# A change to a kernel

A Trainium2 kernel in Tile for eight cores. Each change is traced through the code before it is run; then its result is given, and at the end why.

## The inputs

From the reference program:

~~~python
kernel_name = 'mk_flamingo_gated_d1_seqx_r4_60c537'
~~~

The reference program's inputs, by name, type and shape, before any split over the cores:

~~~text
x: bfloat16 [4, 512, 256]
ctx_512: bfloat16 [4, 512, 128]
g_xattn: bfloat16 [1]
g_ffn: bfloat16 [1]
L0_xattn_Wk: bfloat16 [256, 256]
L0_xattn_bk: bfloat16 [256]
L0_xattn_Wq: bfloat16 [256, 256]
L0_xattn_bq: bfloat16 [256]
L0_xattn_Wv: bfloat16 [256, 256]
L0_xattn_bv: bfloat16 [256]
L0_xattn_Wck: bfloat16 [128, 256]
L0_xattn_bck: bfloat16 [256]
L0_xattn_Wcq: bfloat16 [256, 256]
L0_xattn_bcq: bfloat16 [256]
L0_xattn_Wcv: bfloat16 [128, 256]
L0_xattn_bcv: bfloat16 [256]
L0_xattn_Wp: bfloat16 [256, 256]
L0_xattn_bp: bfloat16 [256]
L0_ffn_Wg: bfloat16 [256, 8]
L0_ffn_Ws1: bfloat16 [256, 512]
L0_ffn_Ws3: bfloat16 [256, 512]
L0_ffn_Ws2: bfloat16 [512, 256]
L0_ffn_We1: bfloat16 [8, 256, 512]
L0_ffn_We3: bfloat16 [8, 256, 512]
L0_ffn_We2: bfloat16 [8, 512, 256]
~~~

## The kernel

This version passes the check below.

~~~python
from contextlib import ExitStack
import concourse.bass as bass
import concourse.tile as tile
from concourse import dve_ops, mybir
from concourse.expressions import RuntimeValue
from concourse.libnrt import ArmIdentity, TRN2_NUM_CORES_PER_NODE, get_dma_mask_from_physical
from concourse.masks import make_identity
BF = mybir.dt.bfloat16
HF = mybir.dt.float16
F32 = mybir.dt.float32
I32 = mybir.dt.int32
AF = mybir.ActivationFunctionType
OP = mybir.AluOpType
AX = mybir.AxisListType
ds = bass.ds
EPS = 1e-5
def input_shard_spec():
    return {
        "x": (("core_a", "core_b"), None, None),
        "ctx_512": (("core_a", "core_b"), None, None),
    }
def kernel(tc, ins, outs):
    nc = tc.nc
    x, ctx = ins["x"][:], ins["ctx_512"][:]
    out = outs[0][:]
    pid = nc.partition_id()
    par = pid % 2
    W = {k.replace("L0_xattn_", "").replace("L0_ffn_", ""): v[:] for k, v in ins.items()}
    with (
        tc.sbuf_pool(name="const", bufs=1) as cp,
        tc.sbuf_pool(name="work", bufs=1) as wp,
        tc.sbuf_pool(name="rot", bufs=3) as rp,
    ):
        def ctile(shape, dt, name):
            return cp.tile(shape, dt, name=name)
        stack = ExitStack()
        stack.enter_context(tc.manual_schedule())
        ppool = ExitStack()
        pp = ppool.enter_context(tc.psum_pool(name="ps", bufs=1))
        def big(shape, dt, name):
            return pp.tile(shape, dt, name=name, tag="big", bufs=3)
        xs = ctile([128, 4, 256], BF, "xs")
        xv = x[0].rearrange("(j p) d -> p j d", p=128)
        cs = ctile([128, 4, 128], BF, "cs")
        nc.sync.dma_start(out=xs[:, 0:2], in_=xv[:, 0:2])
        nc.scalar.dma_start(out=xs[:, 2:4], in_=xv[:, 2:4])
        nc.sync.dma_start(out=cs[:], in_=ctx[0].rearrange("(j p) d -> p j d", p=128))
        def loadw(name, kt, n, eng):
            t = ctile([128, kt, n], BF, "w" + name)
            eng.dma_start(out=t[:], in_=W[name].rearrange("(k p) n -> p k n", p=128))
            return t
        wck = loadw("Wck", 1, 256, nc.scalar)
        wcv = loadw("Wcv", 1, 256, nc.scalar)
        wcq = loadw("Wcq", 2, 256, nc.sync)
        wq = loadw("Wq", 2, 256, nc.sync)
        wk = loadw("Wk", 2, 256, nc.sync)
        wv = loadw("Wv", 2, 256, nc.sync)
        xo = ctile([128, 2, 256], BF, "xo")
        nc.sync.dma_start(out=xo[:], in_=x[0].rearrange("(q p t) d -> t p q d", q=2, t=2)[ds(par, 1)].rearrange("t p q d -> (t p) q d"))
        wpj = loadw("Wp", 2, 256, nc.sync)
        wg = loadw("Wg", 2, 8, nc.sync)
        w1, w3, w2 = [None] * 9, [None] * 9, [None] * 9
        for e in range(9):
            if e == 0:
                s1, s3, s2 = W["Ws1"], W["Ws3"], W["Ws2"]
            else:
                s1, s3, s2 = W["We1"][e - 1], W["We3"][e - 1], W["We2"][e - 1]
            w1[e] = ctile([128, 2, 512], BF, f"w1_{e}")
            w3[e] = ctile([128, 2, 512], BF, f"w3_{e}")
            w2[e] = ctile([128, 4, 256], BF, f"w2_{e}")
            nc.sync.dma_start(out=w1[e][:], in_=s1.rearrange("(k p) n -> p k n", p=128))
            nc.sync.dma_start(out=w3[e][:], in_=s3.rearrange("(k p) n -> p k n", p=128))
            nc.sync.dma_start(out=w2[e][:], in_=s2.rearrange("(k p) n -> p k n", p=128))
        wz = ctile([128, 512], HF, "wz")
        nc.vector.memset(wz[:], 0.0)
        epst = ctile([128, 1], F32, "epst")
        nc.vector.memset(epst[:], EPS)
        dume = ctile([128, 1], F32, "dume")
        nc.scalar.activation(dume[:], epst[:], AF.Exp)
        mhalf = ctile([128, 4], F32, "mhalf")
        nc.vector.memset(mhalf[:], -0.5)
        ones_row = ctile([1, 256], HF, "ones_row")
        nc.vector.memset(ones_row[:], 1.0)
        identb = ctile([128, 128], BF, "identb")
        ident = ctile([128, 128], HF, "ident")
        for t in (identb, ident):
            nc.gpsimd.memset(t[:], 0.0)
            nc.gpsimd.affine_select(out=t[:], in_=t[:], compare_op=OP.not_equal, fill=1.0, base=0, pattern=[[-1, 128]], channel_multiplier=1)
        pm_i = ctile([128, 2], I32, "pm_i")
        nc.gpsimd.iota(pm_i[:], pattern=[[0, 2]], base=0, channel_multiplier=1)
        qcol = ctile([128, 2, 2], BF, "qcol")
        for i, n in enumerate(["bcq", "bq"]):
            nc.gpsimd.dma_start(out=qcol[:, i], in_=W[n].rearrange("(m p) -> p m", p=128), allow_slow_non_contiguous=True)
        va = wp.tile([128, 4, 16, 17], HF, name="va")
        vca = wp.tile([128, 4, 16, 17], HF, name="vca")
        nc.gpsimd.memset(vca[:, :, :, 16:17], 1.0)
        nc.gpsimd.memset(va[:, :, :, 16:17], 1.0)
        warm = pp.tile([128, 512], F32, name="warm", tag="acc1")
        def keep_warm(n):
            for _ in range(n):
                nc.tensor.matmul(warm[:], wz[:, 0:128], wz[:], start=True, stop=True)
        keep_warm(8)
        def ln_stats(src, n, tagp, tiles=False, wp=wp):
            st = wp.tile([128, n, 6], F32, name=tagp + "st")
            mv = wp.tile([128, n, 2], F32, name=tagp + "mv")
            ve = wp.tile([128, n], F32, name=tagp + "ve")
            rs = wp.tile([128, n], F32, name=tagp + "rs")
            for j in range(n):
                nc.vector.bn_stats(st[:, j], src[j] if tiles else src[:, j])
            for j in range(n):
                nc.vector.bn_aggr(mv[:, j], st[:, j])
            nc.vector.tensor_scalar(ve[:], mv[:, :, 1], EPS, None, op0=OP.add)
            nc.gpsimd.tensor_tensor(rs[:], ve[:], mhalf[:, 0:n], op=OP.pow)
            return mv, rs
        def ln_apply(dst, src, j, mv, rs, eng):
            eng.tensor_scalar(dst[:, j], src[:, j], mv[:, j, 0:1], rs[:, j:j + 1], op0=OP.subtract, op1=OP.mult)
        xn = wp.tile([128, 4, 256], HF, name="xn")
        xnT = wp.tile([128, 2, 4, 128], HF, name="xnT")
        cT = wp.tile([128, 4, 128], BF, name="cT")
        kT = wp.tile([128, 2, 512], HF, name="kT")
        kcT = wp.tile([128, 2, 512], HF, name="kcT")
        qm = wp.tile([128, 2, 2, 256], HF, name="qm")
        qcm = wp.tile([128, 2, 2, 256], HF, name="qcm")
        tpc = big([128, 4, 128], BF, "tpc")
        for j in range(4):
            nc.tensor.transpose(tpc[:, j], cs[:, j], identb[:])
        keep_warm(2)
        nc.scalar.copy(cT[:], tpc[:])
        pkc = big([128, 2, 512], F32, "pkc")
        for m in range(2):
            nc.tensor.matmul(pkc[:, m], wck[:, 0, 128 * m:128 * m + 128], cT[:].rearrange("p j t -> p (j t)"), start=True, stop=True)
        pmb = ctile([128, 2], I32, "pmb")
        nc.vector.tensor_scalar(pmb[:], pm_i[:], 4, 1, op0=OP.logical_shift_right, op1=OP.bitwise_and)
        pm = ctile([128, 2], F32, "pm")
        nc.vector.tensor_scalar(pm[:, 0:1], pmb[:, 0:1], 0.0, None, op0=OP.is_equal)
        nc.vector.tensor_scalar(pm[:, 1:2], pmb[:, 1:2], 1.0, None, op0=OP.is_equal)
        mv1, rs1 = ln_stats(xs, 4, "a")
        tri = ctile([128, 128], BF, "tri")
        nc.gpsimd.memset(tri[:], 1.0)
        nc.gpsimd.affine_select(out=tri[:], in_=tri[:], compare_op=OP.is_ge, fill=0.0, base=0, pattern=[[1, 128]], channel_multiplier=-1)
        mask = tri[:].rearrange("k (q t) -> k t q", t=2)[:, ds(par, 1), :]
        podd = {kb: [wp.tile([128, 2, 2, 256], BF, name=f"pod{kb}{i}") for i in range(2)] for kb in (1, 3)}
        for kb in (1, 3):
            for i in range(2):
                nc.gpsimd.memset(podd[kb][i][:, :, :, 64 * kb - 64:64 * kb], 0.0)
        ustr = ctile([128, 128], HF, "ustr")
        nc.gpsimd.memset(ustr[:], 1.0)
        nc.gpsimd.affine_select(out=ustr[:], in_=ustr[:], compare_op=OP.is_gt, fill=0.0, base=0, pattern=[[1, 128]], channel_multiplier=-1)
        ones_sq = ctile([128, 128], HF, "ones_sq")
        nc.gpsimd.memset(ones_sq[:], 1.0)
        iotaf = ctile([128, 513], HF, "iotaf")
        nc.gpsimd.iota(iotaf[:], pattern=[[1, 513]], base=0, channel_multiplier=0, allow_small_or_imprecise_dtypes=True)
        iota8 = ctile([128, 8], F32, "iota8")
        nc.gpsimd.iota(iota8[:], pattern=[[1, 8]], base=0, channel_multiplier=0, allow_small_or_imprecise_dtypes=True)
        ones8 = ctile([128, 8], F32, "ones8")
        nc.gpsimd.memset(ones8[:], 1.0)
        gcol = ctile([128, 2], BF, "gcol")
        nc.gpsimd.dma_start(out=gcol[:, 0:1], in_=W["g_xattn"].unsqueeze(0).to_broadcast([128, 1]), allow_slow_non_contiguous=True)
        nc.gpsimd.dma_start(out=gcol[:, 1:2], in_=W["g_ffn"].unsqueeze(0).to_broadcast([128, 1]), allow_slow_non_contiguous=True)
        bcol = ctile([128, 2, 2], BF, "bcol")
        for i, n in enumerate(["bv", "bcv"]):
            nc.gpsimd.dma_start(out=bcol[:, i, :], in_=W[n].rearrange("(m p) -> p m", p=128), allow_slow_non_contiguous=True)
        bprow = ctile([1, 256], BF, "bprow")
        nc.gpsimd.dma_start(out=bprow[:], in_=W["bp"].unsqueeze(0))
        nc.scalar.copy(kcT[:], pkc[:])
        pvc = big([128, 4, 256], F32, "pvc")
        for j in range(4):
            nc.tensor.matmul(pvc[:, j], cT[:, j], wcv[:, 0], start=True, stop=True)
        keep_warm(2)
        for j in range(4):
            ln_apply(xn, xs, j, mv1, rs1, nc.vector)
        for jj in range(2):
            tpx = pp.tile([128, 2, 2, 128], HF, name="tpx0", tag="acc0") if jj == 0 else big([128, 2, 2, 128], HF, "tpx1")
            for j in range(2):
                for k in range(2):
                    nc.tensor.transpose(tpx[:, k, j], xn[:, 2 * jj + j, 128 * k:128 * k + 128], ident[:])
            (nc.vector.tensor_copy if jj == 1 else nc.scalar.copy)(xnT[:, :, 2 * jj:2 * jj + 2], tpx[:])
        nc.scalar.copy(vca[:, 0:2, :, 0:16], pvc[:, 0:2].rearrange("p j (h d) -> p j h d", h=16))
        nc.scalar.copy(vca[:, 2:4, :, 0:16], pvc[:, 2:4].rearrange("p j (h d) -> p j h d", h=16))
        def qmm(w, bi, m, p):
            for k in range(2):
                nc.tensor.matmul(p, w[:, k, 128 * m:128 * m + 128], xnT[:, k].rearrange("p j (i t) -> p t (j i)", t=2)[:, ds(par, 1), :], start=(k == 0), stop=(k == 1))
        def qevac(dst, bi, m, p):
            nc.vector.scalar_tensor_tensor(dst[:, :, m], p.unsqueeze(1).to_broadcast([128, 2, 256]), qcolf[:, bi, m:m + 1], pm[:].unsqueeze(2).to_broadcast([128, 2, 256]), op0=OP.add, op1=OP.mult)
        qcolf = ctile([128, 2, 2], F32, "qcolf")
        nc.vector.tensor_copy(qcolf[:], qcol[:])
        pqc = big([128, 2, 512], F32, "pqc")
        for m in range(2):
            qmm(wcq, 0, m, pqc[:, m, 0:256])
        pqs = pp.tile([128, 2, 256], F32, name="pqs", tag="acc1")
        for m in range(2):
            qmm(wq, 1, m, pqs[:, m])
        for m in range(2):
            qevac(qcm, 0, m, pqc[:, m, 0:256])
        tg = ctile([128, 2], F32, "tg")
        def kmm(m, k, p):
            nc.tensor.matmul(p, wk[:, k, 128 * m:128 * m + 128], xnT[:, k].rearrange("p j t -> p (j t)"), start=(k == 0), stop=(k == 1))
        pk0 = big([128, 512], F32, "pk0")
        for k in range(2):
            kmm(0, k, pk0[:])
        nc.scalar.copy(kT[:, 0], pk0[:])
        late = {}
        def kproj1(k):
            if k == 0:
                late["k"] = pp.tile([128, 512], F32, name="pk1", tag="acc1")
            kmm(1, k, late["k"][:])
            if k == 1:
                nc.vector.tensor_copy(kT[:, 1], late["k"][:])
        def vproj(j):
            if j % 2 == 0:
                late["v"] = pp.tile([128, 2, 256], F32, name="pv", tag="acc1")
            p = late["v"]
            for k in range(2):
                nc.tensor.matmul(p[:, j % 2], xnT[:, k, j], wv[:, k], start=(k == 0), stop=(k == 1))
            if j % 2:
                nc.vector.tensor_copy(va[:, j - 1:j + 1, :, 0:16], p[:].rearrange("p j (h d) -> p j h d", h=16))
        for m in range(2):
            qevac(qm, 1, m, pqs[:, m])
        hooks = {i: [] for i in range(33)}
        for j in range(4):
            hooks[j].append(lambda j=j: vproj(j))
        for k in range(2):
            hooks[17 + k].append(lambda k=k: kproj1(k))
        cni = wp.tile([1, 8], I32, name="cni")
        ofi = wp.tile([1, 8], I32, name="ofi")
        def shape_loader(eng, strides):
            nm = eng.engine.name
            regs = [eng.alloc_register(f"cnt{nm}{i}") for i in range(8)]
            const = {}
            for v in (1, 2, *strides):
                if v and v not in const:
                    const[v] = eng.alloc_register(f"k{v}{nm}")
                    eng.reg_mov(const[v], v)
            one = (const[1], const[1])
            sh = [[eng.shape_register(8 * k + i) for i in range(8)] for k in range(len(strides))]
            def load(i):
                eng.load(regs[i:i + 4], cni[0:1, i:i + 4])
                for k, st in enumerate(strides):
                    row = (const[st], const[2]) if st else one
                    eng.move_shape(sh[k][i:i + 4], [[(const[1], r), row, one, one] for r in regs[i:i + 4]])
            return *sh, load
        psh, pload = shape_loader(nc.tensor, (0,))
        vsh, vsh2, vload = shape_loader(nc.vector, (256, 260))
        ash, ash2, aload = shape_loader(nc.scalar, (256, 260))
        aofr = [nc.scalar.alloc_register(f"yoff{i}") for i in range(8)]
        aof = [RuntimeValue.of_register_unchecked(r, min_val=0, max_val=512) for r in aofr]
        aof7r = nc.vector.alloc_register("yoff7v")
        aof7 = RuntimeValue.of_register_unchecked(aof7r, min_val=0, max_val=512)
        lmin = wp.tile([1, 1], F32, name="lmin")
        flag = wp.tile([1, 1], I32, name="flag")
        okg = wp.tile([128, 64], F32, name="okg")
        okl = wp.tile([128, 64], F32, name="okl")
        okh = wp.tile([128, 64], HF, name="okh")
        state = {}
        def ffn(po, big, close_psum, scope, sp, mine, fast):
            x1 = sp.tile([128, 2, 256], F32, name="x1")
            xn2 = sp.tile([128, 2, 256], HF, name="xn2")
            xT2 = sp.tile([128, 2, 256], HF, name="xT2")
            mv2, rs2 = ln_stats([po[0][:], po[1][:]], 2, "b", True, sp)
            tx = [big([128, 2, 128], HF, f"tx{i}") for i in range(2)]
            nb2 = sp.tile([128, 1], F32, name="nb2")
            nc.vector.scalar_tensor_tensor(nb2[:], mv2[:, 1, 0:1], -1.0, rs2[:, 1:2], op0=OP.mult, op1=OP.mult)
            nc.vector.tensor_scalar(xn2[:, 0], po[0][:], mv2[:, 0, 0:1], rs2[:, 0:1], op0=OP.subtract, op1=OP.mult)
            nc.scalar.activation(xn2[:, 1], po[1][:], AF.Identity, scale=rs2[:, 1:2], bias=nb2[:])
            for qt in range(2):
                for k in range(2):
                    nc.tensor.transpose(tx[qt][:, k], xn2[:, qt, 128 * k:128 * k + 128], ident[:])
            nc.vector.tensor_copy(xT2[:, :, 0:128], tx[0][:])
            nc.scalar.copy(xT2[:, :, 128:256], tx[1][:])
            pg = big([128, 2, 8], F32, "pg")
            for qt in range(2):
                for k in range(2):
                    nc.tensor.matmul(pg[:, qt], xT2[:, k, 128 * qt:128 * qt + 128], wg[:, k], start=(k == 0), stop=(k == 1))
            for qt in range(2):
                nc.scalar.copy(x1[:, qt], po[qt][:])
            lg = sp.tile([128, 2, 8], F32, name="lg")
            t8 = sp.tile([128, 2, 8], F32, name="t8")
            ix = sp.tile([128, 2, 8], mybir.dt.uint32, name="ix")
            oh = sp.tile([128, 2, 2, 8], HF, name="oh")
            mk = sp.tile([128, 2, 8], HF, name="mk")
            rm = sp.tile([128, 2, 8], F32, name="rm")
            nc.vector.tensor_copy(lg[:], pg[:])
            for qt in range(2):
                nc.vector.max(t8[:, qt], lg[:, qt])
            for qt in range(2):
                nc.vector.max_index(ix[:, qt], t8[:, qt], lg[:, qt])
            nc.vector.tensor_tensor(oh[:], ix[:, :, 0:2].unsqueeze(3).to_broadcast([128, 2, 2, 8]), iota8[:].unsqueeze(1).unsqueeze(1).to_broadcast([128, 2, 2, 8]), op=OP.is_equal)
            nc.vector.tensor_tensor(mk[:], oh[:, :, 0], oh[:, :, 1], op=OP.add)
            close_psum()
            pm_ = scope.enter_context(tc.psum_pool(name="psm", bufs=1, reuse_waits="tile"))
            def bank(shape, dt, name, tag, bufs=1):
                return pm_.tile(shape, dt, name=name, tag=tag, bufs=bufs)
            def gate_up(e, xg, c2, sr):
                p1 = bank([128, 2, 256], F32, "p1", "p1", 2)
                p3 = bank([128, 2, 256], F32, "p3", "p3", 2)
                dyn = (lambda ap: ap) if sr is None else (lambda ap: ap.shape_from_register(sr))
                for p, w in ((p1, w1[e]), (p3, w3[e])):
                    for ci in range(2):
                        c = 2 * c2 + ci
                        for k in range(2):
                            nc.tensor.matmul(dyn(p[:, ci]), w[:, k, 128 * c:128 * c + 128], dyn(xg[:, k]), start=(k == 0), stop=(k == 1), skip_group_check=True)
                return p1, p3
            def act_mul(e, c2, p1, p3, h):
                st = rp.tile([128, 2, 260], F32, name="s", bufs=3)
                s = st[:, :, 0:256]
                ho = h[:, 2 * c2:2 * c2 + 2]
                if e == 0:
                    nc.scalar.activation(s, p1[:], AF.Silu)
                    nc.vector.tensor_tensor(ho, s, p3[:], op=OP.mult)
                else:
                    v = vsh[e - 1]
                    nc.scalar.activation(s.shape_from_register(ash2[e - 1]), p1[:].shape_from_register(ash[e - 1]), AF.Silu)
                    nc.vector.custom_op(dve_ops.TENSOR_MUL_SAT, out=ho.shape_from_register(v), in0=p3[:].shape_from_register(v), in1=s.shape_from_register(vsh2[e - 1]), s0=3.0e38, s1=-3.0e38)
            oneh, xgs, hs = {}, {}, {}
            def onehot(e):
                if e >= 8:
                    return
                P = oneh[e] = rp.tile([128, 2, 256], BF, name="ohe", bufs=4)
                for qt in range(2):
                    nc.vector.tensor_scalar(P[:, qt], iotaf[:, 1:257], rm[:, qt, e:e + 1], None, op0=OP.is_equal)
            def gather(e):
                if e >= 8:
                    return
                p = bank([128, 2, 256], F32, "pxg", "xg", 2)
                P = oneh.pop(e)
                for k in range(2):
                    for qt in range(2):
                        nc.tensor.matmul(p[:, k].shape_from_register(psh[e]), xn2[:, qt, 128 * k:128 * k + 128], P[:, qt].shape_from_register(psh[e]), start=(qt == 0), stop=(qt == 1), skip_group_check=True)
                xgs[e] = p
            def xg_evac(e):
                if e >= 8:
                    return
                p = xgs[e]
                xg = xgs[e] = rp.tile([128, 2, 256], BF, name="xg", bufs=4)
                nc.vector.tensor_copy(xg[:].shape_from_register(vsh[e]), p[:].shape_from_register(vsh[e]))
            h0 = sp.tile([128, 4, 256], HF, name="h0")
            g0 = gate_up(0, xT2, 0, None)
            rk = bank([128, 88], F32, "rk", "xg", 2)
            nc.tensor.matmul(rk[:, 0:8], ustr[:], mk[:, 0], start=True, stop=True)
            nc.tensor.matmul(rk[:, 8:16], ustr[:], mk[:, 1], start=True, stop=False)
            nc.tensor.matmul(rk[:, 8:16], ones_sq[:], mk[:, 0], start=False, stop=True)
            nc.tensor.matmul(rk[:, 16:24], ones_sq[:], mk[:, 0], start=True, stop=False)
            nc.tensor.matmul(rk[:, 16:24], ones_sq[:], mk[:, 1], start=False, stop=True)
            nc.tensor.matmul(rk[:, 24:88], ones_sq[:], okh[:], start=True, stop=True)
            g1 = gate_up(0, xT2, 1, None)
            act_mul(0, 0, *g0, h0)
            nc.vector.scalar_tensor_tensor(rm[:], rk[:, 0:16].rearrange("p (q e) -> p q e", q=2), 1.0, mk[:], op0=OP.add, op1=OP.mult)
            nc.vector.tensor_scalar(cni[:], rk[0:1, 16:24], 1.0, None, op0=OP.max)
            onehot(0)
            rks = sp.tile([128, 88], F32, name="rks")
            nc.vector.tensor_copy(rks[:], rk[:])
            vload(0)
            pload(0)
            p2s = [bank([128, 2, 256], F32, f"p2{i}", f"p2{i}") for i in range(2)]
            for i in range(2):
                nc.tensor.matmul(p2s[i][:], wz[:, 0:128], wz[:], start=True, stop=True, skip_group_check=True)
            act_mul(0, 1, *g1, h0)
            aload(0)
            onehot(1)
            gather(0)
            xg_evac(0)
            onehot(2)
            gather(1)
            xg_evac(1)
            vload(4)
            pload(4)
            onehot(3)
            inc = sp.tile([128, 8], F32, name="inc")
            go = sp.tile([128, 2, 8], F32, name="go")
            pr = sp.tile([128, 2, 2, 8], F32, name="pr")
            sl = sp.tile([128, 2, 2], F32, name="sl")
            sg = sp.tile([128, 2, 2], F32, name="sg")
            sm = sp.tile([128, 2], F32, name="sm")
            nc.scalar.activation(sg[:], t8[:, :, 0:2], AF.Tanh, scale=0.5)
            g = nc.gpsimd
            nc.vector.tensor_tensor_scan(inc[:], ones8[:], rks[:, 16:24], 0.0, OP.mult, OP.add)
            g.tensor_tensor(inc[:], inc[:], rks[:, 16:24], op=OP.subtract)
            g.tensor_copy(ofi[:], inc[0:1])
            g.tensor_tensor(go[:], rks[:, 0:16].rearrange("p (q e) -> p q e", q=2), inc[:].unsqueeze(1).to_broadcast([128, 2, 8]), op=OP.add)
            g.tensor_tensor(pr[:], oh[:], go[:].unsqueeze(2).to_broadcast([128, 2, 2, 8]), op=OP.mult)
            Pw = sp.tile([128, 2, 2, 512], HF, name="Pw")
            PwT = sp.tile([128, 4, 256], HF, name="PwT")
            def slots(i):
                if i == 0:
                    nc.vector.tensor_reduce(sl[:], pr[:], axis=AX.X, op=OP.add)
                    nc.vector.tensor_scalar(sg[:], sg[:], 0.5, 0.5, op0=OP.mult, op1=OP.add)
                    nc.vector.tensor_tensor(sm[:], sg[:, :, 0], sg[:, :, 1], op=OP.add)
                    nc.vector.reciprocal(sm[:], sm[:])
                    nc.vector.tensor_tensor(sg[:], sg[:], sm[:].unsqueeze(2).to_broadcast([128, 2, 2]), op=OP.mult)
                elif i < 5:
                    qt, k = divmod(i - 1, 2)
                    nc.vector.tensor_scalar(Pw[:, qt, k], iotaf[:, 0:512], sl[:, qt, k:k + 1], sg[:, qt, k:k + 1], op0=OP.is_equal, op1=OP.mult)
                    if k == 1:
                        g.tensor_tensor(Pw[:, qt, 0], Pw[:, qt, 0], Pw[:, qt, 1], op=OP.add)
                elif i == 5:
                    nc.vector.load(aof7r, ofi[0:1, 7:8])
                    nc.vector.tensor_reduce(lmin[:], rks[0:1, 24:88], axis=AX.X, op=OP.min)
                    nc.vector.tensor_scalar(flag[:], lmin[:], 127.5, None, op0=OP.is_lt)
                elif i == 6 and fast:
                    state["unsafe"] = nc.values_load(flag[:])
            ycomp = sp.tile([128, 2, 768], HF, name="ycomp")
            def down(e):
                h = hs.pop(e)
                for d in range(2):
                    p2 = p2s[(e + d) % 2 if e == 7 else e % 2]
                    for c in range(4):
                        nc.tensor.matmul(p2[:, d].shape_from_register(psh[e]), w2[e + 1][:, c, 128 * d:128 * d + 128], h[:, c].shape_from_register(psh[e]), start=(c == 0), stop=(c == 3), skip_group_check=True)
                    if e == 7:
                        if d == 0:
                            nc.vector.tensor_copy(ycomp[:, d, ds(aof7, 256)], p2[:, d])
                        else:
                            nc.scalar.copy(ycomp[:, d, ds(aof[e], 256)], p2[:, d])
                if e < 7:
                    nc.scalar.copy(ycomp[:, :, ds(aof[e], 256)], p2[:])
            def shared_down(pout, qt):
                for c in range(4):
                    nc.tensor.matmul(pout[:, qt], h0[:, c, 128 * qt:128 * qt + 128], w2[0][:, c], start=False, stop=False, skip_group_check=True)
            for e in range(8):
                h = hs[e] = rp.tile([128, 4, 256], BF, name="h")
                xg = xgs.pop(e)
                for c2 in range(2):
                    gu = gate_up(e + 1, xg, c2, psh[e])
                    act_mul(e + 1, c2, *gu, h)
                    if c2 == 0:
                        gather(e + 2)
                        xg_evac(e + 2)
                        if e == 0:
                            aload(4)
                            for i in range(0, 8, 4):
                                nc.scalar.load(aofr[i:i + 4], ofi[0:1, i:i + 4])
                onehot(e + 4)
                slots(e)
                if e > 0:
                    down(e - 1)
                if e == 5:
                    pout = bank([128, 2, 256], F32, "pout", "xg", 2)
                    nc.tensor.matmul(pout[:].rearrange("p a b -> p (a b)"), wz[:, 0:128], wz[:], start=True, stop=False, skip_group_check=True)
                    shared_down(pout, 0)
                if e == 6:
                    shared_down(pout, 1)
                if e == 7:
                    ptw = bank([128, 4, 256], HF, "ptw", "xg", 2)
                    for b in range(4):
                        for qt in range(2):
                            nc.tensor.transpose(ptw[:, b, 128 * qt:128 * qt + 128], Pw[:, qt, 0, 128 * b:128 * b + 128], ident[:])
                    nc.vector.tensor_copy(PwT[:], ptw[:])
            down(7)
            ysl = sp.tile([128, 2, 4, 128], HF, name="ysl")
            for d in range(2):
                pty = bank([128, 4, 128], HF, "pty", "p1", 2)
                for b in range(4):
                    nc.tensor.transpose(pty[:, b], ycomp[:, d, 128 * b:128 * b + 128], ident[:])
                (nc.scalar.copy if d else nc.vector.tensor_copy)(ysl[:, d], pty[:])
            for d in range(2):
                for qt in range(2):
                    for b in range(4):
                        nc.tensor.matmul(pout[:, qt, 128 * d:128 * d + 128], PwT[:, b, 128 * qt:128 * qt + 128], ysl[:, d, b], start=False, stop=(b == 3), skip_group_check=True)
            for qt in range(2):
                nc.vector.scalar_tensor_tensor(mine[qt][:], pout[:, qt], tf3[:], x1[:, qt], op0=OP.mult, op1=OP.add)
        yc = wp.tile([128, 2, 2, 2, 128], HF, name="yc")
        rall = wp.tile([128, 4, 2, 8], F32, name="rall")
        steps = [(m, ty, kb, gp) for m in range(2) for ty in range(2) for kb in range(4) for gp in range(2)]
        scs, accs = {}, {}
        def scores(i):
            m, ty, kb, gp = steps[i]
            lo = 64 * kb if ty == 1 else 0
            n = 256 - lo
            sc = scs[i] = big([128, 2, 512], F32, "sc")
            kk, qq = (kcT, qcm) if ty == 0 else (kT, qm)
            for pr in range(2):
                for g in range(2):
                    r0 = 32 * (2 * gp + g)
                    nc.tensor.matmul(sc[:, g, pr * n:pr * n + n], kk[r0:r0 + 32, m, 128 * kb:128 * kb + 128], qq[r0:r0 + 32, pr, m, lo:256], start=(pr == 0), stop=(pr == 1), skip_group_check=True)
        def softmax_pv(i):
            m, ty, kb, gp = steps[i]
            lo = 64 * kb if ty == 1 else 0
            n = 256 - lo
            sc = scs.pop(i)
            if kb == 0 and gp == 0:
                acc = accs[ty] = pp.tile([128, 2, 8, 17], F32, name=f"acc{ty}", tag=f"acc{ty}")
                nc.tensor.matmul(acc[:].rearrange("p a b c -> p (a b c)"), ident[:], wz[:, 0:272], start=True, stop=False, skip_group_check=True)
            acc = accs[ty]
            if ty == 1 and kb % 2:
                P = podd[kb][gp]
            else:
                P = rp.tile([128, 2, 2, 256], BF, name="P", bufs=4)
            nc.scalar.activation(P[:, :, :, lo:256], sc[:, :, 0:2 * n].rearrange("p g (r q) -> p g r q", r=2), AF.Exp, scale=0.25)
            if ty == 1:
                pd = P[:, :, :, lo:lo + 64].rearrange("p g r q -> p (g r) q")
                nc.vector.tensor_tensor(pd, pd, mask.to_broadcast([128, 4, 64]), op=OP.mult)
            for g in range(2):
                for pr in range(2):
                    hh = (2 * gp + g) * 2 + pr
                    vv = (vca if ty == 0 else va)[:, kb, 8 * m + hh, :]
                    for qt in range(lo // 128, 2):
                        nc.tensor.matmul(acc[:, qt, hh, :], P[:, g, pr, 128 * qt:128 * qt + 128], vv, start=False, stop=(kb == 3), skip_group_check=True)
        def normalise(m, ty):
            acc = accs[ty]
            r = rall[:, 2 * m + ty]
            nc.vector.reciprocal(r, acc[:, :, :, 16])
            yv = yc[:, m, ty].rearrange("p q (a b) -> p q a b", a=8)
            nc.vector.tensor_tensor(yv, acc[:, :, :, 0:16], r.unsqueeze(3).to_broadcast([128, 2, 8, 16]), op=OP.mult)
        yT = wp.tile([128, 2, 256], HF, name="yT")
        def ytmm(p, m, ty, qt, first, last):
            nc.tensor.matmul(p, yc[:, m, ty, qt], ident[:], start=first, stop=last, skip_group_check=True)
        def ytrans0():
            t = pp.tile([128, 2, 128], F32, name="ty", tag="acc1")
            for qt in range(2):
                for ty in range(2):
                    ytmm(t[:, qt], 0, ty, qt, ty == 0, ty == 1)
            nc.vector.tensor_copy(yT[:, 0].rearrange("p (a b) -> p a b", a=2), t[:])
        def proj_start(qt):
            po[qt] = pp.tile([128, 256], F32, name="po0", tag="acc0") if qt == 0 else big([128, 256], F32, "po1")
            nc.tensor.matmul(po[qt][:], identb[:], xo[:, qt], start=True, stop=False)
        def proj(qt, m):
            nc.tensor.matmul(po[qt][:], yT[:, m, 128 * qt:128 * qt + 128], wps[:, m], start=False, stop=(m == 1))
        def ytrans1(qt):
            t1[qt] = big([128, 128], F32, f"ty{qt}")
            ytmm(t1[qt][:], 1, 0, qt, True, False)
        po, t1 = {}, {}
        brow = wp.tile([1, 256], HF, name="brow")
        bvs = ctile([128, 2], HF, "bvs")
        wps = ctile([128, 2, 256], HF, "wps")
        tf3 = ctile([128, 1], F32, "tf3")
        def hook_g():
            nc.scalar.activation(tg[:], gcol[:], AF.Exp, scale=2.0)
            nc.vector.tensor_scalar(tg[:], tg[:], 1.0, None, op0=OP.add)
            nc.vector.reciprocal(tg[:], tg[:])
            nc.vector.tensor_scalar(tg[:], tg[:], -2.0, 1.0, op0=OP.mult, op1=OP.add)
            nc.vector.tensor_scalar(tf3[:], tg[:, 1:2], 1.0 / 3.0, None, op0=OP.mult)
            nc.gpsimd.tensor_scalar(wps[:], wpj[:], tg[:, 0:1], None, op0=OP.mult)
            nc.vector.tensor_tensor(bvs[:], bcol[:, 0], bcol[:, 1], op=OP.add)
        def hook_b():
            pb = pp.tile([1, 256], F32, name="pb", tag="acc1")
            for k in range(2):
                nc.tensor.matmul(pb[:], bvs[:, k:k + 1], wps[:, k], start=(k == 0), stop=(k == 1))
            nc.vector.scalar_tensor_tensor(brow[:], bprow[:], tg[0:1, 0:1], pb[:], op0=OP.mult, op1=OP.add)
        hooks[10].append(lambda: normalise(0, 0))
        hooks[12].append(hook_g)
        hooks[16].append(lambda: normalise(0, 1))
        hooks[20].append(ytrans0)
        hooks[22].append(hook_b)
        hooks[26].append(lambda: normalise(1, 0))
        hooks[27].append(lambda: proj_start(0))
        hooks[28].append(lambda: proj(0, 0))
        hooks[30].append(lambda: proj_start(1))
        hooks[30].append(lambda: proj(1, 0))
        hooks[31].append(lambda: ytrans1(0))
        scores(0)
        scores(1)
        for i in range(32):
            if i + 2 < 32:
                scores(i + 2)
            for hk in hooks[i]:
                hk()
            softmax_pv(i)
        nc.scalar.activation(dume[:], epst[:], AF.Silu)
        ytrans1(1)
        for qt in range(2):
            nc.tensor.matmul(po[qt][:], ones_row[:, 0:128], brow[:], start=False, stop=False)
        r = rall[:, 3]
        nc.vector.reciprocal(r, accs[1][:, :, :, 16])
        for qt in range(2):
            yv = yc[:, 1, 1, qt].rearrange("p (a b) -> p a b", a=8)
            nc.vector.tensor_tensor(yv, accs[1][:, qt, :, 0:16], r[:, qt].unsqueeze(2).to_broadcast([128, 8, 16]), op=OP.mult)
        for qt in range(2):
            ytmm(t1[qt][:], 1, 1, qt, False, True)
            (nc.scalar.copy if qt else nc.vector.tensor_copy)(yT[:, 1, 128 * qt:128 * qt + 128], t1[qt][:])
        for qt in range(2):
            proj(qt, 1)
        warm2 = pp.tile([128, 512], F32, name="warm2", tag="acc1")
        def keep_warm2(n):
            for _ in range(n):
                nc.tensor.matmul(warm2[:], wz[:, 0:128], wz[:], start=True, stop=True)
        keep_warm2(6)
        rf = rall[:].rearrange("p a b c -> p (a b c)")
        nc.gpsimd.tensor_scalar(okg[:], rf, 1e-20, None, op0=OP.is_ge)
        nc.gpsimd.tensor_scalar(okl[:], rf, 1e20, None, op0=OP.is_le)
        nc.gpsimd.tensor_tensor(okh[:], okg[:], okl[:], op=OP.mult)
        mine = [wp.tile([128, 256], BF, name=f"mine{qt}") for qt in range(2)]
        with ExitStack() as scope:
            ffn(po, big, ppool.close, scope, wp, mine, True)
        with tc.If(state["unsafe"] > 0, preferred_fallthrough_block=False), ExitStack() as scope:
            sp = scope.enter_context(tc.sbuf_pool(name="slow", bufs=1))
            pool2 = ExitStack()
            ps = pool2.enter_context(tc.psum_pool(name="pslow", bufs=1))
            pv2 = sp.tile([128, 2], F32, name="pv2")
            nc.gpsimd.iota(pv2[:], pattern=[[1, 2]], base=0, channel_multiplier=0, allow_small_or_imprecise_dtypes=True)
            see, hid = [], []
            for qt in range(2):
                ik = sp.tile([128, 512], F32, name=f"ik{qt}")
                nc.gpsimd.iota(ik[:], pattern=[[1, 512]], base=-256 * qt, channel_multiplier=-2, allow_small_or_imprecise_dtypes=True)
                c = sp.tile([128, 512], F32, name=f"see{qt}")
                d = sp.tile([128, 512], F32, name=f"hid{qt}")
                nc.vector.tensor_scalar(c[:], ik[:], pv2[:, ds(par, 1)], None, op0=OP.is_le)
                nc.vector.tensor_scalar(d[:], c[:], 1.0, 1e30, op0=OP.subtract, op1=OP.mult)
                see.append(c)
                hid.append(d)
            for ty in range(2):
                kk, qq, vv = (kcT, qcm, vca) if ty == 0 else (kT, qm, va)
                for m in range(2):
                    for hh in range(8):
                        r0, prt = 32 * (hh // 2), hh % 2
                        for qt in range(2):
                            sc = ps.tile([128, 512], F32, name="sc", bufs=2)
                            nc.tensor.matmul(sc[:], qq[r0:r0 + 32, prt, m, 128 * qt:128 * qt + 128], kk[r0:r0 + 32, m, :], start=True, stop=True)
                            src = sc
                            if ty == 1:
                                src = rp.tile([128, 512], F32, name="ssc", bufs=2)
                                nc.vector.tensor_tensor(src[:], sc[:], see[qt][:], op=OP.mult)
                                nc.vector.tensor_tensor(src[:], src[:], hid[qt][:], op=OP.add)
                            mx = rp.tile([128, 1], F32, name="mx", bufs=2)
                            nc.vector.tensor_reduce(mx[:], src[:], axis=AX.X, op=OP.max)
                            nc.vector.tensor_scalar(mx[:], mx[:], -0.25, None, op0=OP.mult)
                            pe = rp.tile([128, 512], BF, name="pe", bufs=2)
                            nc.scalar.activation(pe[:], src[:], AF.Exp, scale=0.25, bias=mx[:])
                            pt = ps.tile([128, 4, 128], BF, name="pt", bufs=2)
                            for kb in range(4):
                                nc.tensor.transpose(pt[:, kb], pe[:, 128 * kb:128 * kb + 128], identb[:])
                            pts = rp.tile([128, 4, 128], BF, name="pts", bufs=2)
                            nc.vector.tensor_copy(pts[:], pt[:])
                            ac = ps.tile([128, 17], F32, name="ac", bufs=2)
                            for kb in range(4):
                                nc.tensor.matmul(ac[:], pts[:, kb], vv[:, kb, 8 * m + hh, :], start=(kb == 0), stop=(kb == 3))
                            rr = rp.tile([128, 1], F32, name="rr", bufs=2)
                            nc.vector.reciprocal(rr[:], ac[:, 16:17])
                            nc.vector.tensor_scalar(yc[:, m, ty, qt, 16 * hh:16 * hh + 16], ac[:, 0:16], rr[:], None, op0=OP.mult)
            po2 = [ps.tile([128, 256], F32, name=f"po{qt}", tag=("sc", "pt")[qt], bufs=2) for qt in range(2)]
            for m in range(2):
                t = ps.tile([128, 2, 128], F32, name="ty", tag="ac", bufs=2)
                for qt in range(2):
                    for ty in range(2):
                        ytmm(t[:, qt], m, ty, qt, ty == 0, ty == 1)
                nc.vector.tensor_copy(yT[:, m].rearrange("p (a b) -> p a b", a=2), t[:])
            for qt in range(2):
                nc.tensor.matmul(po2[qt][:], identb[:], xo[:, qt], start=True, stop=False)
                nc.tensor.matmul(po2[qt][:], ones_row[:, 0:128], brow[:], start=False, stop=False)
                for m in range(2):
                    nc.tensor.matmul(po2[qt][:], yT[:, m, 128 * qt:128 * qt + 128], wps[:, m], start=False, stop=(m == 1))
            ffn(po2, lambda shape, dt, name: ps.tile(shape, dt, name=name, tag="ac", bufs=2), pool2.close, scope, sp, mine, False)
        stack.close()
        every = [wp.tile([128, 8, 256], BF, name=f"every{q}") for q in range(2)]
        ov = out.rearrange("b (q p t) d -> q p b (t d)", q=2, t=2)
        ev = [every[q][:].rearrange("p (b t) d -> p b (t d)", t=2) for q in range(2)]
        core_at = {}
        for k in range(4 * TRN2_NUM_CORES_PER_NODE):
            a = ArmIdentity(k, n=4 * TRN2_NUM_CORES_PER_NODE)
            core_at[a.pa.node_id, a.logical] = a.pa
        ET = mybir.EngineType
        with tc.collective(replica_groups=[list(range(8))], shared_outs=[every[0][:], every[1][:]], sems=2) as cc:
            for arm in tc.SwitchCoreId([ET.Pool, ET.SP, ET.Activation]):
                node, first, rank = arm.pa.node_id, arm.logical - arm.logical % 8, arm.logical % 8
                peers = [core_at[node, first + r] for r in range(8)]
                masks = [get_dma_mask_from_physical(p.phys, peers[0].phys) for p in peers]
                for q in range(2):
                    cc.remote_dma(every[q][:, rank, :], mine[q][:], remote_sem=cc.sems[q], pid=peers[0].pnc, routing_id=peers[0].rid, dma_engine_mask=masks[rank])
                if rank == 0:
                    for q in range(2):
                        cc.wait_inc(cc.sems[q], sum(m.bit_count() for m in masks), acquire=[every[q][:]])
                    for q, eng in ((0, nc.sync), (1, nc.scalar)):
                        eng.dma_start(out=ov[q], in_=ev[q])
~~~

## The check

Each version is built for the chip and then run in the instruction-level simulator with its race detector on. The run must end, and the outputs must be finite and agree with the reference within bounds. A version can fail by a data race, a semaphore race, a deadlock, NaN or inf, wrong values, a read of memory that it has not written, or a refusal by the build. The simulator fills memory that was never written with NaN and refuses most reads of bytes that still belong to an earlier tile. Tile gives a tile its slot at its first write; tiles of one tag take their slots in the order in which the code first writes them, while other ready work may be reordered; a deadlock over slots is found when the kernel is built.

## Change 1, to the kernel above

~~~diff
--- before.py
+++ after.py
@@ -79,6 +79,8 @@
         nc.scalar.activation(dume[:], epst[:], AF.Exp)
         mhalf = ctile([128, 4], F32, "mhalf")
         nc.vector.memset(mhalf[:], -0.5)
+        mone = ctile([128, 2], F32, "mone")
+        nc.vector.memset(mone[:], -1.0)
         ones_row = ctile([1, 256], HF, "ones_row")
         nc.vector.memset(ones_row[:], 1.0)
         identb = ctile([128, 128], BF, "identb")
@@ -343,50 +345,50 @@
             nc.tensor.matmul(rk[:, 16:24], ones_sq[:], mk[:, 1], start=False, stop=True)
             nc.tensor.matmul(rk[:, 24:88], ones_sq[:], okh[:], start=True, stop=True)
             g1 = gate_up(0, xT2, 1, None)
-            act_mul(0, 0, *g0, h0)
-            nc.vector.scalar_tensor_tensor(rm[:], rk[:, 0:16].rearrange("p (q e) -> p q e", q=2), 1.0, mk[:], op0=OP.add, op1=OP.mult)
-            nc.vector.tensor_scalar(cni[:], rk[0:1, 16:24], 1.0, None, op0=OP.max)
-            onehot(0)
-            rks = sp.tile([128, 88], F32, name="rks")
-            nc.vector.tensor_copy(rks[:], rk[:])
-            vload(0)
-            pload(0)
             p2s = [bank([128, 2, 256], F32, f"p2{i}", f"p2{i}") for i in range(2)]
             for i in range(2):
                 nc.tensor.matmul(p2s[i][:], wz[:, 0:128], wz[:], start=True, stop=True, skip_group_check=True)
-            act_mul(0, 1, *g1, h0)
-            aload(0)
-            onehot(1)
-            gather(0)
-            xg_evac(0)
-            onehot(2)
-            gather(1)
-            xg_evac(1)
-            vload(4)
-            pload(4)
-            onehot(3)
             inc = sp.tile([128, 8], F32, name="inc")
             go = sp.tile([128, 2, 8], F32, name="go")
             pr = sp.tile([128, 2, 2, 8], F32, name="pr")
             sl = sp.tile([128, 2, 2], F32, name="sl")
             sg = sp.tile([128, 2, 2], F32, name="sg")
             sm = sp.tile([128, 2], F32, name="sm")
+            Pw = sp.tile([128, 2, 2, 512], HF, name="Pw")
+            PwT = sp.tile([128, 4, 256], HF, name="PwT")
+            rks = sp.tile([128, 88], F32, name="rks")
+            g = nc.gpsimd
+            act_mul(0, 0, *g0, h0)
+            nc.vector.scalar_tensor_tensor(rm[:], rk[:, 0:16].rearrange("p (q e) -> p q e", q=2), 1.0, mk[:], op0=OP.add, op1=OP.mult)
+            nc.vector.tensor_scalar(cni[:], rk[0:1, 16:24], 1.0, None, op0=OP.max)
+            onehot(0)
+            nc.scalar.copy(rks[:], rk[:])
             nc.scalar.activation(sg[:], t8[:, :, 0:2], AF.Tanh, scale=0.5)
-            g = nc.gpsimd
+            vload(0)
+            pload(0)
+            gather(0)
+            onehot(1)
+            xg_evac(0)
+            act_mul(0, 1, *g1, h0)
+            aload(0)
+            aload(4)
+            gather(1)
+            xg_evac(1)
             nc.vector.tensor_tensor_scan(inc[:], ones8[:], rks[:, 16:24], 0.0, OP.mult, OP.add)
+            onehot(2)
+            vload(4)
+            pload(4)
+            g.tensor_scalar(sg[:], sg[:], 0.5, 0.5, op0=OP.mult, op1=OP.add)
+            g.tensor_tensor(sm[:], sg[:, :, 0], sg[:, :, 1], op=OP.add)
+            g.tensor_tensor(sm[:], sm[:], mone[:], op=OP.pow)
+            g.tensor_tensor(sg[:], sg[:], sm[:].unsqueeze(2).to_broadcast([128, 2, 2]), op=OP.mult)
             g.tensor_tensor(inc[:], inc[:], rks[:, 16:24], op=OP.subtract)
             g.tensor_copy(ofi[:], inc[0:1])
             g.tensor_tensor(go[:], rks[:, 0:16].rearrange("p (q e) -> p q e", q=2), inc[:].unsqueeze(1).to_broadcast([128, 2, 8]), op=OP.add)
             g.tensor_tensor(pr[:], oh[:], go[:].unsqueeze(2).to_broadcast([128, 2, 2, 8]), op=OP.mult)
-            Pw = sp.tile([128, 2, 2, 512], HF, name="Pw")
-            PwT = sp.tile([128, 4, 256], HF, name="PwT")
             def slots(i):
                 if i == 0:
                     nc.vector.tensor_reduce(sl[:], pr[:], axis=AX.X, op=OP.add)
-                    nc.vector.tensor_scalar(sg[:], sg[:], 0.5, 0.5, op0=OP.mult, op1=OP.add)
-                    nc.vector.tensor_tensor(sm[:], sg[:, :, 0], sg[:, :, 1], op=OP.add)
-                    nc.vector.reciprocal(sm[:], sm[:])
-                    nc.vector.tensor_tensor(sg[:], sg[:], sm[:].unsqueeze(2).to_broadcast([128, 2, 2]), op=OP.mult)
                 elif i < 5:
                     qt, k = divmod(i - 1, 2)
                     nc.vector.tensor_scalar(Pw[:, qt, k], iotaf[:, 0:512], sl[:, qt, k:k + 1], sg[:, qt, k:k + 1], op0=OP.is_equal, op1=OP.mult)
@@ -402,7 +404,7 @@
             def down(e):
                 h = hs.pop(e)
                 for d in range(2):
-                    p2 = p2s[(e + d) % 2 if e == 7 else e % 2]
+                    p2 = bank([128, 2, 256], F32, "p2x", "p3", 2) if e == 7 and d == 1 else p2s[e % 2]
                     for c in range(4):
                         nc.tensor.matmul(p2[:, d].shape_from_register(psh[e]), w2[e + 1][:, c, 128 * d:128 * d + 128], h[:, c].shape_from_register(psh[e]), start=(c == 0), stop=(c == 3), skip_group_check=True)
                     if e == 7:
@@ -424,10 +426,10 @@
                     if c2 == 0:
                         gather(e + 2)
                         xg_evac(e + 2)
-                        if e == 0:
-                            aload(4)
-                            for i in range(0, 8, 4):
-                                nc.scalar.load(aofr[i:i + 4], ofi[0:1, i:i + 4])
+                if e == 0:
+                    for i in range(0, 8, 4):
+                        nc.scalar.load(aofr[i:i + 4], ofi[0:1, i:i + 4])
+                    onehot(3)
                 onehot(e + 4)
                 slots(e)
                 if e > 0:
@@ -450,7 +452,7 @@
                 pty = bank([128, 4, 128], HF, "pty", "p1", 2)
                 for b in range(4):
                     nc.tensor.transpose(pty[:, b], ycomp[:, d, 128 * b:128 * b + 128], ident[:])
-                (nc.scalar.copy if d else nc.vector.tensor_copy)(ysl[:, d], pty[:])
+                nc.vector.tensor_copy(ysl[:, d], pty[:])
             for d in range(2):
                 for qt in range(2):
                     for b in range(4):
~~~

### Trace

1. Hunks in order.
   - Constants: adds `mone`, [128,2] F32, memset to -1.0 on VectorE.
   - `ffn` middle: moves the `p2s` allocation and its two zero matmuls (tags `p20`, `p21`) ahead of `act_mul(0, 0, ...)`. It moves the small tiles up, puts the `rks` copy on ScalarE, reorders loads, gathers and evacuations, and moves the gating arithmetic on `sg` and `sm` to GpSimd, with `pow` by `mone` in place of the reciprocal.
   - `slots(0)`: keeps only the `sl` reduce.
   - `down`: for e=7, d=1 it takes a new PSUM tile `p2x`, tag `p3`, 2 slots, in place of `p2s[0]`.
   - Expert loop: `aload(4)` leaves; the `aofr` loads and `onehot(3)` go after the c2 loop of e=0.
   - Tail: both `pty` evacuations go to VectorE.

2. `mone`. It is written before any use, in a bufs=1 pool, under its own name. The use is `g.tensor_tensor(sm[:], sm[:], mone[:], op=OP.pow)`: both inputs and the output are [128,2] F32 in SBUF. GpSimd cannot access PSUM, but nothing here is in PSUM. `ln_stats` issues the same operation with `mhalf`. The value is 1/(sg0+sg1), equal to the removed reciprocal; sg is 0.5·tanh+0.5 and so positive in practice. Closed by the operands.

3. `rks` on ScalarE. `nc.scalar.copy(rks[:], rk[:])` reads PSUM, which ScalarE may do. All 88 columns of `rk` are written: 0:8, 8:16, 16:24, 24:88. The readers (the scan, `inc`, `go`, and `lmin` in `slots(5)`) come later in the code, and Tile adds the cross-engine waits. VectorE and ScalarE both read the `rk` bank; Tile serializes accesses to one bank by two engines within a tensor.

4. Does the tag `xg` (2 slots) deadlock? The order of first writes is rk, pxg0, pxg1, pxg2 and so on. `gather(0)` takes the free slot. `gather(1)` needs the release of `rk`, whose readers are `rm`, `cni` and the `rks` copy, all issued earlier. `gather(2)` needs `xg_evac(0)`, also earlier. No cycle forms.

5. Registers. `pload(0)` comes before `gather(0)`, and fills psh[0..3], so `gather(1)` to `gather(3)` are covered; `pload(4)` precedes the expert loop. `vload(0)` precedes `xg_evac(0)`. `aload(0)` and `aload(4)` precede the loop, and need only `cni`. The `aofr` loads in e=0 come before `down(0)`, which is issued in e=1, and read `ofi` after `g.tensor_copy(ofi[:], inc[0:1])`. `aof7r` is loaded in `slots(5)`, before `down(7)`.

6. One-hots. `ohe` has 4 buffers. Tiles 0, 1 and 2 are written before the loop. In e=0, `gather(2)` pops 2, then `onehot(3)` and `onehot(4)` run. Tile 4 reuses the slot of tile 0, whose gather is long issued. `gather(3)` runs in e=1, after `onehot(3)`. A middle trip, e=4: `gather(6)` uses the tile written at e=2. These hold.

7. Gating. Tanh writes `sg`; GpSimd then affinely maps it, adds, takes the power and multiplies. `Pw` in `slots(1..4)` reads `sg` on VectorE afterwards, under the same tile name. GpSimd's cores are not ordered by consecutive instructions, but each step here is partition-local, so each core reads its own 16 partitions; Tile tracks the dependencies as well.

8. `p2s` moved earlier. The zero matmuls read `wz` only, and the tags `p20` and `p21` are first written once each. The bank count is p1 2 + p3 2 + xg 2 + p20 + p21 = 8, the whole of PSUM; `p2x` adds a tile, not a bank.

9. `p2x`. Who writes the bytes that its reader takes? The matmul destination is `p2[:, d].shape_from_register(psh[e])`. In `load` that shape is `[(const[1], r), row, one, one]`, and for the tensor engine's stride 0 `row` is `one`. So each matmul writes r columns, where r is the count of expert 7: 512 assignments over 8 experts, around 64, with a minimum of 1. The reader is `nc.scalar.copy(ycomp[:, d, ds(aof[e], 256)], p2[:, d])`, with no shape register: all 256 columns.

10. What covered columns r..255 before? `p2s[0]` at d=1 had been filled by `nc.tensor.matmul(p2s[i][:], wz[:, 0:128], wz[:], ...)`, 512 columns of zeros. `p2x` has no such fill. Its slot in tag `p3` last held a `p3` tile of e=7, c2=0: the two `p3` tiles of the last trip take the two slots, and `p2x` follows them. So columns r..255 of `p2x[:, 1]` hold that earlier tile's bytes, or nothing written for this tile.

11. Does the result use those columns? Expert 7 starts near 512 − r, so the surplus lands at ycomp columns 512 and up, and `pty` reads only 0:512. The surplus is numerically dead. That saves the values but not the read: the copy itself takes bytes that `p2x` never wrote, and the simulator refuses such a read. Only r = 256 would cover them, which means every token of the core choosing expert 7. The d=0 half uses `p2s[1]`, which is zero-filled, and is sound.

12. Slot order for `p2x`: it waits for `act_mul(8, 0)`, already issued, so no deadlock. The `pty` evacuations on VectorE read PSUM and write SBUF, which is legal; `pty` keeps its 2 slots in `p1`.

13. Weighing. The reordering, register loads and GpSimd moves all close on printed lines. One fault stands: the 256-column copy of a tile with about r written columns, met at the tail in `down(7)` on any schedule. The residual doubt is whether a register-shaped write marks the full extent as owned. The forecast is a refused read of stale or unwritten PSUM.

Verdict before the run: it reads memory that it has not written, or goes out of bounds (chance of passing: 10 in 100).

### Result

The version read memory that it had not written, or went out of bounds.

~~~text
concourse.bass_interp.WorkerFailure: Worker process crashed during simulation: 1 (exit code 1), 2 (exit code 1), 3 (exit code 1), 4 (exit code 1), 5 (exit code 1), 6 (exit code 1), 7 (exit code 1), 8 (exit code 1)
Worker 1 raised RuntimeError: Attempt to read data for psum tensor p2x_1436 (id: 108) accessed memory that's potentially conflicting with
- p3_958 (line 294, id: 60)
- p3_1101 (line 294, id: 74)
- p3_1288 (line 294, 
~~~

## Trying a fix

Steps 9 to 11 found it: p2x_1436 is the tile named "p2x", the p3 tiles are its slot's earlier owners, and down(7) copies 256 columns of its d=1 half. That half needs the zero fill that p2s has; no other new tile lacks one.

~~~diff
--- before.py
+++ after.py
@@ -406,4 +406,6 @@
                 for d in range(2):
                     p2 = bank([128, 2, 256], F32, "p2x", "p3", 2) if e == 7 and d == 1 else p2s[e % 2]
+                    if e == 7 and d == 1:
+                        nc.tensor.matmul(p2[:, d], wz[:, 0:128], wz[:, 0:256], start=True, stop=True, skip_group_check=True)
                     for c in range(4):
                         nc.tensor.matmul(p2[:, d].shape_from_register(psh[e]), w2[e + 1][:, c, 128 * d:128 * d + 128], h[:, c].shape_from_register(psh[e]), start=(c == 0), stop=(c == 3), skip_group_check=True)
~~~

The fill writes all 256 columns of p2x[:, 1] before the register-shaped matmuls overwrite the first r, in TensorE queue order. Its slot waits only for act_mul(8, 0), issued earlier, so no cycle forms and the eight banks stay eight. Surplus zeros land from ycomp column 512 on, which pty never reads. What remains is a second fault in the moved gating or tail, hidden by the early stop; none shows in the code. Chance of passing: 88 in 100.

The patched version passed the check.

The run confirms that the zero fill ends the refused read and that nothing behind it fails; the patched version was not run on a chip. It cures the fault, keeps `p2x` in tag `p3`, and gives up only one extra matmul on TensorE. A register-shaped copy in `down(7)` is another place to mend, but ScalarE's loaded shapes have two rows. The moved hunks passed together; none was tested alone.

## Why change 1 failed

The deciding rule is the check's own: most reads of bytes that still belong to an earlier tile are refused, this copy's among them, whether or not the result uses them. In the passing kernel d=1 used `p2s[0]`, which `nc.tensor.matmul(p2s[i][:], wz[:, 0:128], wz[:], ...)` had filled over all 512 columns.

On a chip the surplus should do no harm: expert 7 is last, its rows end at 512 when counts sum to 512, the surplus lands from column 512 of `ycomp` on, and only columns 0 to 511 are transposed. A count raised from 0 to 1 by `op0=OP.max` leaves this unchanged, since offsets come from `rks`. The zero fill therefore changes no output there; what it cures is the read of bytes that `p2x` did not write.

The trace in hindsight. Steps 9 to 11 decided it.

Step 10 is false in "columns r..255 of `p2x[:, 1]` hold that earlier tile's bytes". The `p3` tile of e=7, c2=0 did hold the slot last, but its matmuls take their width from the same `psh[7]`, so it wrote none of those columns. What they hold comes from older `p3` tiles of that slot. The step's alternative, "or nothing written for this tile", holds.

Step 11 holds, "Only r = 256 would cover them" included: each of 256 tokens picks two distinct experts, so 256 is the largest count.

The first result settles the doubt in step 13: a register-shaped write does not mark the full extent as owned. The patched version's pass agrees, since a full-width write of that half was enough.

To carry over. When a tile whose writes take their width from a register is replaced by a fresh tile, check that something writes every column of the fresh tile that a fixed-width read takes, as the zero fill did for the old tile.
